# A change to a kernel

A Trainium2 kernel in raw Bass. Each change is traced through the code before it is run; then its result is given, and at the end why.

## The inputs

From the reference program:

~~~python
kernel_name = 'mk_decoder_preln_d2_seqx_r4_5e934d'
~~~

The reference program's inputs, by name, type and shape:

~~~text
x: float32 [8, 512, 256]
ctx_1024: float32 [8, 512, 256]
fside_BxSxS2_0: float32 [8, 512, 512]
mask_BxSxS2_ik1: int32 [8, 512, 512]
L0_attn_Wq: float32 [256, 256]
L0_attn_bq: float32 [256]
L0_attn_Wk: float32 [256, 256]
L0_attn_bk: float32 [256]
L0_attn_Wv: float32 [256, 256]
L0_attn_bv: float32 [256]
L0_attn_Wo: float32 [256, 256]
L0_attn_bo: float32 [256]
L0_xattn_w_q: float32 [256, 256]
L0_xattn_w_kv: float32 [512, 256]
L0_xattn_w_out: float32 [256, 256]
L0_xattn_b_out: float32 [256]
L0_ffn_w_gate: int32 [768, 256]
L0_ffn_w_up: int32 [768, 256]
L0_ffn_w_down: int32 [256, 768]
L1_attn_q_w: float32 [256, 256]
L1_attn_q_b: float32 [256]
L1_attn_kv_w: float32 [256, 512]
L1_attn_kv_b: float32 [512]
L1_attn_o_w: float32 [256, 256]
L1_attn_o_b: float32 [256]
L1_xattn_wq_k: float32 [256, 256]
L1_xattn_wq_b: float32 [256]
L1_xattn_wk_k: float32 [256, 256]
L1_xattn_wk_b: float32 [256]
L1_xattn_wv_k: float32 [256, 256]
L1_xattn_wv_b: float32 [256]
L1_xattn_wo_k: float32 [256, 256]
L1_xattn_wo_b: float32 [256]
L1_ffn_w1: float32 [1024, 256]
L1_ffn_w2: float32 [256, 1024]
~~~

## The kernel

This version passes the check below. Parts that the changes do not touch are left out, as marked.

~~~python
from contextlib import ExitStack
import numpy as np
import concourse.bass as bass
from concourse import mybir
from concourse.alu_op_type import AluOpType as ALU
ACT = mybir.ActivationFunctionType
AX = mybir.AxisListType
F32 = mybir.dt.float32
BF16 = mybir.dt.bfloat16
I32 = mybir.dt.int32
P = 128
B, S, D, H = 8, 512, 256, 16
DH = D // H
T = S // P
F = D // P
G = H // 4
# ... lines 17 to 19 left out
NPART = 6 * DH
R_POS = NPART
R_MAX = NPART + 2
# ... lines 23 to 25 left out
STACK = 48
RUNS = ((0, 3), (3, 2), (5, 1))
ISCALE = 1.0 / DH ** 0.5
NEG_CAUSAL = -float(2.0 ** 100)
NEG_MASK = 999292928.0 / ISCALE
MAGIC = 12582912.0
NW = 3
class Phase:
    def __init__(self, name, n, src, dst, causal=False, rope=False, cross=False, weighted=False):
        self.name, self.n, self.src, self.dst = name, n, src, dst
        self.causal, self.rope, self.cross, self.weighted = causal, rope, cross, weighted
        self.w = n % 2
    def q0(self, kt):
        return P * kt if self.causal else 0
    def keys(self, qt):
        return P * (qt + 1) if self.causal else S
class Step:
# ... lines 43 to 49 stand in the diff
    unit, new = step.unit, step.new
# ... lines 51 to 133 stand in the diff
        total = {}
        for t, step in enumerate(steps):
            for item in order_of(step):
                kind = item[0]
                keys = [kind] + ["ring"] * (kind in RING_ITEMS)
# ... lines 139 to 142 left out
    def ring(self, t, item):
        return self.n[(t, item)]["ring"]
    def count(self, t, item):
        return self.n[(t, item)][item[0]]
    def has(self, t, item):
        return (t, item) in self.n
# ... lines 149 to 151 left out
    nc.sync.sem_clear(range(numbers[0], numbers[-1] + 1))
    nc.all_engine_barrier()
class Attention:
# ... lines 155 to 161 stand in the diff
            return ctx.enter_context(nc.sbuf_tensor(f"{name}_g{group}", shape, dt))
        def ps(name, shape, dt):
            return ctx.enter_context(nc.psum_tensor(f"{name}_g{group}", shape, dt))
# ... lines 165 to 168 left out
        self.ident = sb("ident", [P, P], F32)
# ... lines 170 to 173 left out
        self.qs = sb("qs", [P, 2, H, S], BF16)
        self.ks = sb("ks", [P, 2, H, S], BF16)
        self.v = sb("v", [P, 2, T, H, 32], F32)
        self.probs = sb("probs", [P, 2, 4, S], F32)
# ... lines 178 to 181 left out
        self.ctxT = sb("ctxT", [P, F, S], F32)
        self.f32 = {"q": sb("q32", [P, F, S], F32), "k": sb("k32", [P, F, S], F32)}
        self.parts = {x: sb(f"parts_{x}", [P, 3, F, S], BF16) for x in "qk"}
# ... lines 185 to 189 left out
        self.mx = sb("mx", [P, 2, T, 4], F32)
# ... lines 191 to 194 left out
        self.inv = sb("inv", [P, T, 4], F32)
        self.o_norm = sb("o_norm", [P, T, D], F32)
        self.oT = sb("oT", [P, F, S], F32)
        if group == 0:
            self.cos = sb("cos", [P, S], F32)
# ... lines 200 to 212 stand in the diff
        self.sem = {name: ctx.enter_context(nc.semaphore(f"{name}_{group}")) for name in self.SEMS}
        self.setup_sem = [ctx.enter_context(nc.semaphore(f"setup{i}_{group}")) for i in range(3)]
    def setup(self, phases):
        nc, d, s = self.nc, self.dram, self.setup_sem
        loads, made, _ = s
        with nc.Block() as block:
            @block.sync
            def _(sp):
                n = 0
                def load(dst, src):
                    nonlocal n
                    sp.dma_start(dst, src).then_inc(loads, 16)
                    n += 16
# ... lines 226 to 233 left out
                load(self.tri_qk[:], d["mats"][1])
                load(self.tri_kq[:], d["mats"][2])
                load(self.diag[:], d["mats"][3])
# ... lines 237 to 254 stand in the diff
    def block(self, steps):
        nc = self.nc
        pl = Places(steps)
        with nc.Block() as block:
            @block.sync
            def _(sp):
                self.sync_program(sp, steps, pl)
            @block.gpsimd
            def _(pool):
                self.pool_program(pool, steps, pl)
            @block.scalar
            def _(act):
                self.act_program(act, steps, pl)
            @block.vector
            def _(dve):
                self.dve_program(dve, steps, pl)
            @block.tensor
            def _(pe):
                self.pe_program(pe, steps, pl)
        self.clear(self.sem.values())
    def fill_wait(self, pe, k):
        if k >= NW:
            pe.wait_ge(self.sem[f"free{k % NW}"], k // NW)
    def filled_wait(self, eng, k):
        eng.wait_ge(self.sem["filled"], k + 1)
    def freed(self, ins, k):
        ins.then_inc(self.sem[f"free{k % NW}"], 1)
    def taken_wait(self, eng, pl, t, item):
        if pl.has(t, item):
            k = pl.ring(t, item)
            eng.wait_ge(self.sem[f"free{k % NW}"], k // NW + 1)
    def pe_past(self, eng, pl, t, item):
        if pl.has(t, item):
            eng.wait_ge(self.sem["filled"], pl.ring(t, item) + 1)
    def sync_program(self, sp, steps, pl):
        d, s = self.dram, self.sem
        news = [t for t, st in enumerate(steps) if st.new]
        masks = 0
        y_n = 0
        g_n = [0] * T
        def load_x(t):
            sp.dma_start(self.xin[:], d[steps[t].new[0].src][steps[t].new[1]].rearrange("(t p) f -> p t f", p=P)).then_inc(s["x_in"], 16)
# ... lines 297 to 316 stand in the diff
                    ph, b, par = st.tail
                    self.taken_wait(sp, pl, t, ("out", 1))
                    sp.dma_start(d[ph.dst][b].rearrange("(t p) f -> p t f", p=P), self.xres[:, par]).then_inc(s["y_out"], 16)
# ... lines 320 to 328 left out
                elif kind == "stack":
# ... lines 330 to 333 left out
                    if self.units_before(steps, t):
                        sp.wait_ge(s["values_made"], self.units_before(steps, t))
                    stack = self.qs if x == "q" else self.ks
                    for run, (j, n) in enumerate(RUNS):
                        src = scr[0:n] if x == "q" else scr[run:run + 1].broadcast_to([n, DH, H, S])
                        sp.dma_start(stack[DH * j:DH * (j + n), par, :, :], src).then_inc(s[f"stack_{x}_in"], 16)
                elif kind == "mask_load":
                    ph, b, par = st.new
                    i = item[1]
                    if i == 0:
# ... lines 344 to 350 stand in the diff
                    n = news.index(t) + 1
                    sp.wait_ge(s["xn_made"], n)
                    sp.wait_ge(s["xres_made"], n)
# ... lines 354 to 357 left out
                elif kind == "negT":
                    ph, b, par = st.unit if item[1] == "unit" else st.new
                    n = pl.count(t, item)
                    self.taken_wait(sp, pl, t, item)
                    if n:
# ... lines 363 to 376 stand in the diff
            nctx = sum(steps[t].new[0].cross for t in news)
            if nctx:
# ... lines 379 to 386 stand in the diff
            sp.wait_ge(s["y_out"], 16 * y_n)
    def pool_program(self, pool, steps, pl):
        nc, s = self.nc, self.sem
        news = [t for t, st in enumerate(steps) if st.new]
        for t, st in enumerate(steps):
            for item in order_of(st):
                kind = item[0]
                if kind == "stats":
                    n = news.index(t)
                    pool.wait_ge(s["stats_made"], 2 * n + 2)
                    nc.gpsimd.tensor_scalar(self.veps[:], self.mv[:, :, 1], EPS, None, ALU.add).then_inc(s["eps_added"], 1)
                    pool.wait_ge(s["eps_added"], n + 1)
                    nc.gpsimd.tensor_tensor(self.rstd[:], self.veps[:], self.mhalf[:], ALU.pow).then_inc(s["rstd_made"], 1)
                elif kind == "xT" and item[1] == 1:
# ... lines 401 to 407 stand in the diff
                    nc.gpsimd.tensor_tensor(self.turned[:], self.turned[:], self.sin[:, None, :].broadcast_to([P, F, S]),
                                            ALU.mult).then_inc(s["rope_sin"], 1)
                elif kind == "cast1":
# ... lines 411 to 419 left out
                elif kind == "res":
                    ph, b, par = st.new
                    if st.tail:
                        pool.wait_ge(s["y_out"], 16 * sum(bool(q.tail) for q in steps[:t + 1]))
                    nc.gpsimd.tensor_tensor(self.xres[:, par], self.xin[:],
                                            self.bias_o[:, ph.w:ph.w + 1, :].broadcast_to([P, T, D]),
# ... lines 426 to 443 stand in the diff
        for t, st in enumerate(steps):
            for item in order_of(st):
                kind = item[0]
                if kind == "scores":
                    ph, b, par = st.unit
                    _, u, half = item
                    U = pl.count(t, item) // 2
                    q0 = ph.q0(u % T)
                    act.wait_ge(s["scores_made"], 2 * U + half + 1)
                    if U >= 2:
# ... lines 454 to 459 stand in the diff
                    g = item[1]
                    self.pe_past(act, pl, t, ("gather", g - 1, "unit") if g else ("gather", G - 1, "tail"))
                    nc.scalar.activation(self.o_sum[:], self.acc[:], ACT.Copy).then_inc(s["acc_saved"], 1)
                elif kind == "turn":
                    k = pl.ring(t, item)
                    self.filled_wait(act, k)
# ... lines 466 to 493 left out
                elif kind == "cast2":
                    n = pl.count(t, item)
                    act.wait_ge(s["part_made"], 2 * n + 1)
                    nc.scalar.activation(self.parts[item[1]][:, 1], self.f32[item[1]][:], ACT.Copy).then_inc(s["cast_made"], 1)
                elif kind == "mask":
                    par = st.new[2]
                    i = item[1]
                    act.wait_ge(s[f"mask_in{masks % 2}"], 16 * (masks // 2 + 1))
# ... lines 502 to 511 stand in the diff
                    k = pl.ring(t, item)
                    n = pl.count(t, item)
                    self.filled_wait(act, k)
# ... lines 515 to 520 left out
    def dve_program(self, dve, steps, pl):
        nc, s = self.nc, self.sem
        news = [t for t, st in enumerate(steps) if st.new]
        for t, st in enumerate(steps):
            for item in order_of(st):
# ... lines 526 to 535 left out
                    ins.then_inc(s["stats_made"], 1)
                elif kind == "norm":
                    n = news.index(t)
# ... lines 539 to 545 stand in the diff
                    ins.then_inc(s["xn_made"], 1)
                elif kind == "rope1":
                    n = pl.count(t, item)
                    x = self.f32[item[1]]
                    self.taken_wait(dve, pl, t, (item[1], 0))
                    self.taken_wait(dve, pl, t, (item[1], 1))
# ... lines 552 to 574 left out
                elif kind == "max":
                    _, who, h, qt = item
                    ph, b, par = st.unit if who == "unit" else st.new
                    k = pl.ring(t, item)
# ... lines 579 to 592 stand in the diff
                    n = pl.count(t, item)
                    for qt in range(T):
                        self.taken_wait(dve, pl, t, ("max", who, 4 * g + 3, qt))
# ... lines 596 to 598 left out
                    nc.vector.tensor_scalar(self.mp[:, pc, :, 0, :], self.mx[:, pc], -1.0, None, ALU.mult).then_inc(s["neg1_made"], 1)
# ... lines 600 to 607 left out
                elif kind == "gather":
                    g = item[1]
                    k = pl.ring(t, item)
                    n = pl.count(t, item)
                    bank = self.w[k % NW][:].rearrange("p (t h i) -> p t h i", t=T, i=32)
                    self.filled_wait(dve, k)
# ... lines 614 to 620 stand in the diff
                    self.freed(nc.vector.tensor_tensor(
                        self.o_norm[:, :, 64 * g:64 * g + 64].rearrange("p t (h i) -> p t h i", i=DH),
                        bank[:, :, :, 0:DH], self.inv[:, :, :, None].broadcast_to([P, T, 4, DH]), ALU.mult), k)
                elif kind == "out":
                    ph, b, par = st.tail
                    r = item[1]
                    k = pl.ring(t, item)
                    self.filled_wait(dve, k)
# ... lines 629 to 644 stand in the diff
        return sum(bool(q.new and q.new[0].weighted) for q in steps[:t + 1])
    def pe_program(self, pe, steps, pl):
        nc, s = self.nc, self.sem
        news = [t for t, st in enumerate(steps) if st.new]
        mm = nc.tensor.matmul
        for t, st in enumerate(steps):
            for item in order_of(st):
                kind = item[0]
                if kind in RING_ITEMS:
                    k = pl.ring(t, item)
                    bank = self.w[k % NW]
                if kind == "scores":
                    ph, b, par = st.unit
                    _, u, half = item
                    U = pl.count(t, item) // 2
                    g, kt = u // T, u % T
                    q0 = ph.q0(kt)
# ... lines 662 to 689 stand in the diff
                        if t and steps[t - 1].new:
                            pe.wait_ge(s["v_init"], news.index(t - 1) + 1)
# ... lines 692 to 710 stand in the diff
                    if who == "unit" or t:
                        at = (t, ("save", g)) if who == "unit" else (t - 1, ("save", g))
                        if pl.has(*at):
                            pe.wait_ge(s["acc_saved"], pl.count(*at) + 1)
                    self.fill_wait(pe, k)
                    for qt in range(T):
                        ins = nc.tensor.transpose(bank[:, qt * P:(qt + 1) * P], self.o_sum[:, qt * P:(qt + 1) * P], self.ident[:])
                    ins.then_inc(s["filled"], 1)
# ... lines 719 to 745 left out
                elif kind in ("q", "k", "v"):
# ... lines 747 to 755 left out
                    if kind == "v":
                        for j in range(2):
                            kt = 2 * item[1] + j
# ... lines 759 to 766 left out
                    ins.then_inc(s["filled"], 1)
                elif kind == "max":
                    _, who, h, qt = item
                    ph, b, par = st.unit if who == "unit" else st.new
                    if who == "new" and h == 0 and qt == 0:
# ... lines 772 to 779 stand in the diff
                             start=True, stop=not ph.causal)
                    if ph.causal:
                        ins = mm(bank[:, nk - P:nk], self.diag[:], self.tri_qk[:], start=False, stop=True)
                    ins.then_inc(s["filled"], 1)
                elif kind == "negT":
                    pe.wait_ge(s["neg_made"], pl.count(t, ("neg",) + item[1:]) + 1)
                    self.fill_wait(pe, k)
# ... lines 787 to 791 left out
    def run(self, phases):
# ... lines 793 to 795 left out
        def at(i):
# ... lines 797 to 799 left out
        for n, ph in enumerate(phases):
# ... lines 801 to 806 left out
FFN_NW = 8
class Ffn:
    def __init__(self, nc, ctx, dram, tag, src, dst, sems):
        self.nc, self.ctx, self.dram, self.tag, self.src, self.dst = nc, ctx, dram, tag, src, dst
        self.ident = self.sb("ident", [P, P], F32)
# ... lines 812 to 822 left out
        self.sem = {n: ctx.enter_context(nc.semaphore(f"{n}_{tag}")) for n in names}
    def sb(self, name, shape, dt):
        return self.ctx.enter_context(self.nc.sbuf_tensor(f"{name}_{self.tag}", shape, dt))
# ... lines 826 to 829 left out
        for t, item in order:
# ... lines 831 to 834 left out
    def count(self, t, item):
        return self.n[(t, item)][0]
    def ring(self, t, item):
        return self.n[(t, item)][1]
    def fill_wait(self, pe, k):
        if k >= FFN_NW:
            pe.wait_ge(self.sem[f"free{k % FFN_NW}"], k // FFN_NW)
    def freed(self, ins, k):
        ins.then_inc(self.sem[f"free{k % FFN_NW}"], 1)
    def filled_wait(self, eng, k):
        eng.wait_ge(self.sem["filled"], k + 1)
    def taken_wait(self, eng, t, item):
        if (t, item) in self.n:
            k = self.ring(t, item)
            eng.wait_ge(self.sem[f"free{k % FFN_NW}"], k // FFN_NW + 1)
    def pe_past(self, eng, t, item):
        if (t, item) in self.n:
            eng.wait_ge(self.sem["filled"], self.ring(t, item) + 1)
# ... lines 853 to 876 left out
        def load(b):
            sp.dma_start(self.xin[:, b % NX], d[self.src][b].rearrange("(t p) f -> p t f", p=P)).then_inc(s[f"x_in{b % NX}"], 16)
# ... lines 879 to 899 left out
        for qt in range(T):
# ... lines 901 to 903 left out
        for qt in range(T):
# ... lines 905 to 909 left out
        for qt in range(T):
# ... lines 911 to 913 left out
class GatedFfn(Ffn):
    SCALE = 1.0 / 127.0
    RING = ("xT", "gate", "up", "down")
# ... lines 917 to 927 left out
    def __init__(self, nc, ctx, dram):
        super().__init__(nc, ctx, dram, "gated", "y1", "y2", "cast_made part_made silu_made".split())
        sb = self.sb
# ... lines 931 to 940 left out
        self.setup_sem = [ctx.enter_context(nc.semaphore(f"setup{i}_gated")) for i in range(2)]
    def setup(self):
        nc, d = self.nc, self.dram
        loads, made = self.setup_sem
# ... lines 945 to 965 left out
        for t, item in order:
# ... lines 967 to 975 left out
        for t, item in order:
# ... lines 977 to 1000 left out
        return next(key for key, (c, _) in self.n.items() if key[1][0] == kind and c == n)
    def dve_program(self, dve, order):
        nc, s = self.nc, self.sem
        for t, item in order:
# ... lines 1005 to 1029 left out
        mm = nc.tensor.matmul
        for t, item in order:
# ... lines 1032 to 1062 left out
class TernaryFfn(Ffn):
    RING = ("xT", "hid", "hT", "out")
# ... lines 1065 to 1079 left out
    def __init__(self, nc, ctx, dram):
        super().__init__(nc, ctx, dram, "ternary", "y4", "out",
                         "xstat_made xmagic_made xq_made gelu_made hstat_made hmagic_made hq_made".split())
        sb = self.sb
# ... lines 1084 to 1104 left out
        self.setup_sem = [ctx.enter_context(nc.semaphore(f"setup{i}_ternary")) for i in range(4)]
    def setup(self):
        nc, d = self.nc, self.dram
        loads, made, chain, summed = self.setup_sem
# ... lines 1109 to 1145 left out
        for t, item in order:
# ... lines 1147 to 1157 left out
        for t, item in order:
# ... lines 1159 to 1182 left out
        return next(key for key, (c, _) in self.n.items() if key[1][0] == kind and c == n)
    def dve_program(self, dve, order):
        nc, s = self.nc, self.sem
        for t, item in order:
# ... lines 1187 to 1240 left out
    def pe_program(self, pe, order):
        nc, s = self.nc, self.sem
        mm = nc.tensor.matmul
        for t, item in order:
# ... lines 1245 to 1272 left out
            elif kind == "out":
                n = self.count(t, item)
                self.taken_wait(pe, t, ("hT", item[1]))
                self.fill_wait(pe, k)
                for h in range(NH1):
                    ins = mm(bank[:, 0:D], self.hqT[:, n % 2, h, :], self.w2[:, h, :], start=h == 0, stop=h == NH1 - 1)
            ins.then_inc(s["filled"], 1)
def program(nc, d):
# ... lines 1281 to 1290 stand in the diff
        with ExitStack() as ctx:
            Attention(nc, ctx, d, 1).run(c[:min(stages - 3, 2)])
    if stages >= 6:
# ... lines 1294 to 1304 left out
def constants():
# ... lines 1306 to 1308 left out
    mats = np.stack([eye, i[None, :] > i[:, None], i[:, None] > i[None, :], eye * NEG_CAUSAL, eye * NEG_MASK]).astype(bf)
# ... lines 1310 to 1313 left out
    slopes = np.zeros((2, 2, H, S), np.float32)
    slopes[1] = (np.arange(1, H + 1) / H / ISCALE)[None, :, None]
    return {"ident": eye, "mats": mats, "key_rows": key_rows.astype(bf), "slopes": slopes.astype(bf), "rope": rope_tables()}
def laid_out(i):
# ... lines 1318 to 1324 left out
    b = [[i[f"L0_attn_b{m}"] for m in "qkvo"],
         [none, none, none, i["L0_xattn_b_out"]],
         [i["L1_attn_q_b"], kv_b[:D], kv_b[D:], i["L1_attn_o_b"]],
# ... lines 1328 to 1335 stand in the diff
    return {k: c(v) for k, v in {**out, **constants()}.items()}
def kernel(**inputs):
    import concourse.bacc as bacc
# ... lines 1339 to 1350 left out
~~~

## The check

Each version is built for the chip and then run in the instruction-level simulator with its race detector on. The run must end, and the outputs must be finite and agree with the reference within bounds. A version can fail by a data race, a semaphore race, a deadlock, NaN or inf, wrong values, a read of memory that it has not written, or a refusal by the build. The simulator fills memory that was never written with NaN and refuses most reads of bytes that still belong to an earlier tile. The race detector takes semaphore waits and drains, with what follows from them, as order. Queue order serves between TensorE's matmuls and transposes, except in the row-tile case below; on another engine it does not order a compute instruction's write after an earlier compute instruction's read, whatever the distance. It also counts as data races, when nothing orders them, two engines on one PSUM bank and 32-partition quadrant, reads included; two matmuls from different row tiles of one tiling mode into one bank and quadrant; and two Pool instructions in which different Q7 cores both read or both write the same 16 partitions, the cores being counted from each operand's start partition. A wait on an engine's compute instruction covers its earlier compute instructions. Most reads of SBUF or PSUM bytes last written under another tensor's name are refused, padding included.

## Change 1, to the kernel above

~~~diff
--- before.py
+++ after.py
@@ -43,7 +43,28 @@
     def __init__(self, tail, unit, new):
         self.tail, self.unit, self.new = tail, unit, new
 EARLY_HEADS = 6
+POOL_HEADS = 1
 SLOTS = G * T
+TAIL_PLAN = {"gather": 0, "turn": 0.75, "out 0": 1.5, "out 1": 1.75}
+UNIT_PLAN = {"neg": 0.75, "negT": 1.25, "gather": 5.25}
+PLANS = {
+    "rope": {"stats": 0.25, "norm": 0.75, "xT": 1.25, "q": 2, "k": 2.25, "rope1 q": 2.75, "rope2 q": 3.5, "rope1 k": 3.5,
+             "cast1 q": 3.75, "rope2 k": 4.25, "cast2 q": 4.5, "cast1 k": 4.5, "send q": 5.25, "cast2 k": 5.25,
+             "stack q": 6, "send k": 6.25, "stack k": 7, "v 0": 6.25, "res": 6.75, "v 1": 7.25},
+    "plain": {"stats": 0.25, "norm": 0.75, "xT": 1.25, "q": 2, "k": 2.75, "cast1 q": 3, "cast2 q": 3.75, "cast1 k": 4,
+              "cast2 k": 4.75, "send q": 4.75, "stack q": 5.75, "send k": 5.75, "stack k": 6.75, "v 0": 6.25,
+              "res": 6.75, "v 1": 7.25},
+    "cross": {"stats": 0.25, "k": 0.5, "norm": 0.75, "xT": 1.25, "cast1 k": 1.5, "q": 2, "cast2 k": 2.25, "send k": 3,
+              "cast1 q": 3.25, "stack k": 3.75, "cast2 q": 4, "send q": 5, "stack q": 6, "v 0": 6.25, "res": 6.75,
+              "v 1": 7.25},
+}
+PLANS["weighted"] = dict(PLANS["cross"])
+MASK_PLAN = {"mask_load": 3.0, "mask": 4.5, "step": 0.75}
+def expand(name):
+    kind, *rest = name.split()
+    if kind in ("turn", "xT", "q", "k"):
+        return [(kind, m) for m in range(2)]
+    return [(kind, *(int(r) if r.isdigit() else r for r in rest))]
 def max_items(who, h):
     return [("max", who, h, qt) for qt in range(T)]
 def order_of(step):
@@ -51,83 +72,62 @@
     side = [[] for _ in range(4 * SLOTS + 4)]
     maxima = [[] for _ in range(SLOTS + 1)]
     def put(at, *items):
-        side[int(4 * at)] += items
+        side[min(int(4 * at), 4 * SLOTS - 1)] += items
     def search(who, h, slot):
         maxima[slot] += max_items(who, h)
         if h % 4 == 3:
-            put(slot + 0.75, ("neg", who, h // 4))
-            put(slot + (0.75 if slot == SLOTS - 1 else 1.25), ("negT", who, h // 4))
+            put(slot + UNIT_PLAN["neg"], ("neg", who, h // 4))
+            put(slot + UNIT_PLAN["negT"], ("negT", who, h // 4))
     if unit:
-        for h in range(EARLY_HEADS, H):
-            search("unit", h, h - EARLY_HEADS)
+        if not unit[0].weighted:
+            for h in range(EARLY_HEADS, H):
+                search("unit", h, h - EARLY_HEADS)
         for g in range(G - 1):
-            put(T * g + 5.25, ("gather", g, "unit"))
+            put(T * g + UNIT_PLAN["gather"] + unit[0].weighted, ("gather", g, "unit"))
     if step.tail:
-        put(0, ("gather", G - 1, "tail"))
-        put(0.75, ("turn", 0), ("turn", 1))
-        put(1.5, ("out", 0))
-        put(1.75, ("out", 1))
+        for name, at in TAIL_PLAN.items():
+            put(at, *([("gather", G - 1, "tail")] if name == "gather" else expand(name)))
     if new:
         ph = new[0]
-        put(0.25, ("stats",))
-        put(0.75, ("norm",))
-        put(1.25, ("xT", 0), ("xT", 1))
-        put(2.0, ("q", 0), ("q", 1))
-        if ph.cross:
-            put(0.5, ("k", 0), ("k", 1))
-            put(1.5, ("cast1", "k"))
-            put(2.25, ("cast2", "k"))
-            put(3.0, ("send", "k"))
-            put(3.25, ("cast1", "q"))
-            put(3.75, ("stack", "k"))
-            put(4.0, ("cast2", "q"))
-            put(5.0, ("send", "q"))
-            put(6.0, ("stack", "q"))
-        elif ph.rope:
-            put(2.25, ("k", 0), ("k", 1))
-            put(2.75, ("rope1", "q"))
-            put(3.5, ("rope2", "q"), ("rope1", "k"))
-            put(3.75, ("cast1", "q"))
-            put(4.25, ("rope2", "k"))
-            put(4.5, ("cast2", "q"), ("cast1", "k"))
-            put(5.25, ("send", "q"), ("cast2", "k"))
-            put(6.0, ("stack", "q"))
-            put(6.25, ("send", "k"))
-            put(7.0, ("stack", "k"))
+        plan = PLANS["rope" if ph.rope else "weighted" if ph.weighted else "cross" if ph.cross else "plain"]
+        for name, at in plan.items():
+            put(at, *expand(name))
+        if ph.weighted:
+            for i in range(T):
+                put(MASK_PLAN["mask_load"] + MASK_PLAN["step"] * i, ("mask_load", i))
+                put(MASK_PLAN["mask"] + MASK_PLAN["step"] * i, ("mask", i))
         else:
-            put(2.75, ("k", 0), ("k", 1))
-            put(3.0, ("cast1", "q"))
-            put(3.75, ("cast2", "q"))
-            put(4.0, ("cast1", "k"))
-            put(4.75, ("send", "q"), ("cast2", "k"))
-            put(5.75, ("stack", "q"), ("send", "k"))
-            put(6.75, ("stack", "k"))
-        put(6.25, ("v", 0))
-        put(6.75, ("res",))
-        put(7.25, ("v", 1))
-        if ph.weighted:
-            for i in range(2 * T):
-                put(3.0 + 0.75 * i, ("mask_load", i))
-                put(4.5 + 0.75 * i, ("mask", i))
-        for h in range(EARLY_HEADS):
-            search("new", h, SLOTS - EARLY_HEADS + h)
+            for h in range(EARLY_HEADS):
+                search("new", h, SLOTS - EARLY_HEADS + h)
     items = []
+    if unit and unit[0].weighted:
+        side += [[]] * 4
+        for u in range(SLOTS + 2):
+            if u < SLOTS:
+                items += [("wscores", u, 0), ("wscores", u, 1)] + side[4 * u] + [("wscores", u, 2), ("wscores", u, 3)]
+                items += [("wexp", u), ("weigh", u)]
+            else:
+                items += side[4 * u]
+            turned = [("trans", u - 1, j) for j in (2, 3, 1, 0)] if 1 <= u <= SLOTS else []
+            items += turned[:2]
+            if u >= 2:
+                items.append(("values", u - 2))
+                if (u - 2) % T == T - 1:
+                    items.append(("save", (u - 2) // T))
+            items += side[4 * u + 1] + side[4 * u + 2] + turned[2:] + side[4 * u + 3]
+        return items
     for u in range(SLOTS + 1):
         m = maxima[u]
-        weighted = unit and unit[0].weighted
-        if weighted and u >= 1:
-            items.append(("weigh", u - 1))
         scores = [[("scores", u, half)] if unit and u < SLOTS else [] for half in range(2)]
         values = []
         if unit and u >= 1:
             values.append(("values", u - 1))
             if (u - 1) % T == T - 1:
                 values.append(("save", (u - 1) // T))
-        early = 4 if weighted else 3
         items += scores[0] + m[:1] + side[4 * u] + scores[1] + m[1:2] + side[4 * u + 1]
-        items += m[2:early] + side[4 * u + 2] + values + m[early:] + side[4 * u + 3]
+        items += m[2:3] + side[4 * u + 2] + values + m[3:] + side[4 * u + 3]
     return items
-RING_ITEMS = ("gather", "turn", "out", "max", "negT", "xT", "q", "k", "v")
+RING_ITEMS = ("gather", "turn", "out", "max", "negT", "xT", "q", "k", "v", "trans")
 class Places:
     def __init__(self, steps):
         self.n = {}
@@ -155,7 +155,8 @@
     SEMS = ("x_in ctx_in stats_made rstd_made eps_added xn_made xres_made v_init filled free0 free1 free2 "
             "rope_turned rope_sin rope_cos rope_made cast_made part_made parts_q_out parts_k_out stack_q_in stack_k_in scores_made "
             "probs_made values_made acc_saved inv_made neg1_made neg2_made neg3_made neg_made max_rows_in y_out "
-            "mask_in0 mask_in1 mask_made g_in0 g_in1 g_in2 g_in3 pool_weighed dve_weighed slope_in").split()
+            "mask_in0 mask_in1 mask_made g_in0 g_in1 g_in2 g_in3 pool_weighed "
+            "wscores_made wmax_made wneg_made wexp_made").split()
     def __init__(self, nc, ctx, dram, group):
         self.nc, self.dram, self.group = nc, dram, group
         def sb(name, shape, dt):
@@ -200,13 +201,14 @@
             self.sin = sb("sin", [P, S], F32)
             self.turned = sb("turned", [P, F, S], F32)
         else:
-            self.ones_right = sb("ones_right", [P, 32], F32)
-            self.diag2 = sb("diag2", [P, P], BF16)
             self.gT = sb("gT", [P, T, S], F32)
-            self.maskT = sb("maskT", [P, 2, T, S], BF16)
+            self.gq = sb("gq", [P, T, S], F32)
             self.mneg = sb("mneg", [P, 2, T, S], BF16)
+            self.wmx = sb("wmx", [P, 2, 4], F32)
+            self.wneg = sb("wneg", [P, 2, 4], F32)
+            self.sums = sb("sums", [P, 2, T, H], F32)
+            self.pT = sb("pT", [P, 4, S], F32)
             self.mask_raw = self.xn[:].rearrange("p t f -> p (t f)").bitcast(I32).rearrange("p (a c) -> p a c", a=2)
-            self.wprobs = sb("wprobs", [P, 4, S], F32)
         self.e = [ps(f"e{i}", [P, 2, S], F32) for i in range(2)]
         self.acc = ps("acc", [P, S], F32)
         self.w = [ps(f"w{i}", [P, S], F32) for i in range(NW)]
@@ -237,18 +239,13 @@
                 if self.group == 0:
                     load(self.cos[:], d["rope"][0])
                     load(self.sin[:], d["rope"][1])
-                else:
-                    load(self.diag2[:], d["mats"][4])
                 for par in range(2):
                     load(self.ks[R_POS:K_ALL, par, :, :], d["key_rows"])
-                    load(self.qs[R_POS:R_MAX, par, :, :], d["slopes"][0])
+                    load(self.qs[R_POS:R_MAX, par, :, :], d["slopes"][self.group])
                 sp.wait_ge(loads, n)
             @block.vector
             def _(dve):
                 nc.vector.memset(self.mhalf[:], -0.5).then_inc(made, 1)
-                if self.group == 1:
-                    nc.vector.memset(self.ones_right[:, 0:16], 0.0).then_inc(made, 1)
-                    nc.vector.memset(self.ones_right[:, 16:32], 1.0).then_inc(made, 1)
         self.clear(s)
     def clear(self, sems):
         clear_all(self.nc, sems)
@@ -297,20 +294,20 @@
         def load_ctx(t):
             if steps[t].new[0].cross:
                 sp.dma_start(self.ctxT[:], d["ctxT"][steps[t].new[1]].rearrange("(f p) c -> p f c", p=P)).then_inc(s["ctx_in"], 16)
+        def load_g(b, qt):
+            q = slice(qt * P, (qt + 1) * P)
+            sp.dma_start(self.gq[:, qt, :], d["g"][b, q, :]).then_inc(s[f"g_in{qt}"], 16)
+            sp.dma_start(self.gT[:, :, q], d["gT"][b][:, q].rearrange("(k p) c -> p k c", p=P)).then_inc(s[f"g_in{qt}"], 16)
+            g_n[qt] += 1
         for t, st in enumerate(steps):
             if news and t == news[0]:
                 load_x(t)
                 load_ctx(t)
             if st.new:
                 ph, b, par = st.new
-                if self.group == 1:
-                    if self.units_before(steps, t):
-                        sp.wait_ge(s["values_made"], self.units_before(steps, t))
-                    sp.dma_start(self.qs[R_POS:R_MAX, par, :, :], d["slopes"][1 if ph.n == 2 else 0]).then_inc(s["slope_in"], 16)
-            if st.unit and st.unit[0].weighted and not (t and steps[t - 1].unit[0].weighted):
-                for kt in range(T):
-                    sp.dma_start(self.gT[:, kt, :], d["gT"][st.unit[1], kt * P:(kt + 1) * P, :]).then_inc(s[f"g_in{kt}"], 16)
-                    g_n[kt] += 1
+                if ph.weighted and not (st.unit and st.unit[0].weighted):
+                    for qt in range(T):
+                        load_g(b, qt)
             for item in order_of(st):
                 kind = item[0]
                 if kind == "out" and item[1] == 1:
@@ -344,7 +341,7 @@
                         self.pe_past(sp, pl, t, ("xT", 1))
                     if masks >= 2:
                         sp.wait_ge(s["mask_made"], masks - 1)
-                    src = (d["maskT"] if i < 4 else d["mask"])[b, (i % 4) * P:(i % 4 + 1) * P, :]
+                    src = d["mask"][b, i * P:(i + 1) * P, :]
                     sp.dma_start(self.mask_raw[:, masks % 2, :], src).then_inc(s[f"mask_in{masks % 2}"], 16)
                     masks += 1
                 elif kind == "res" and t + 1 in news:
@@ -363,14 +360,12 @@
                         sp.wait_ge(s["max_rows_in"], 16 * n)
                     g = item[2]
                     sp.dma_start(self.qs[R_MAX:R_MAX + 3, par, 4 * g:4 * g + 4, :], self.mrows[:, n % 2, :]).then_inc(s["max_rows_in"], 16)
-                elif kind == "values" and st.unit[0].weighted and item[1] >= 12 and t + 1 < len(steps) \
-                        and steps[t + 1].unit and steps[t + 1].unit[0].weighted:
-                    kt = item[1] - 12
-                    U = pl.count(t, ("weigh", item[1]))
-                    sp.wait_ge(s["pool_weighed"], U + 1)
-                    sp.wait_ge(s["dve_weighed"], U + 1)
-                    sp.dma_start(self.gT[:, kt, :], d["gT"][steps[t + 1].unit[1], kt * P:(kt + 1) * P, :]).then_inc(s[f"g_in{kt}"], 16)
-                    g_n[kt] += 1
+                elif kind == "values" and st.unit[0].weighted and item[1] >= 12 and st.new:
+                    u = item[1]
+                    sp.wait_ge(s["pool_weighed"], pl.count(t, ("weigh", u)) + 1)
+                    for j in range(POOL_HEADS, 4):
+                        self.taken_wait(sp, pl, t, ("trans", u, j))
+                    load_g(st.new[1], u - 12)
         tot = pl.total
         if news:
             sp.wait_ge(s["x_in"], 16 * len(news))
@@ -379,8 +374,9 @@
                 sp.wait_ge(s["ctx_in"], 16 * nctx)
             sp.wait_ge(s["stack_q_in"], STACK * len(news))
             sp.wait_ge(s["stack_k_in"], STACK * len(news))
-            if self.group == 1:
-                sp.wait_ge(s["slope_in"], 16 * len(news))
+            for qt in range(T):
+                if g_n[qt]:
+                    sp.wait_ge(s[f"g_in{qt}"], 32 * g_n[qt])
         if tot.get("negT"):
             sp.wait_ge(s["max_rows_in"], 16 * tot["negT"])
         if y_n:
@@ -401,7 +397,7 @@
                     ph, b, par = st.new
                     if self.units_before(steps, t):
                         pool.wait_ge(s["values_made"], self.units_before(steps, t))
-                    nc.gpsimd.memset(self.v[:, par, :, :, 16:32], 0.0 if ph.weighted else 1.0).then_inc(s["v_init"], 1)
+                    nc.gpsimd.memset(self.v[:, par, :, :, 16:32], 1.0).then_inc(s["v_init"], 1)
                 elif kind == "rope1":
                     n = pl.count(t, item)
                     pool.wait_ge(s["rope_turned"], n + 1)
@@ -426,18 +422,17 @@
                                             ALU.add).then_inc(s["xres_made"], 1)
                 elif kind == "weigh":
                     u = item[1]
-                    U = pl.count(t, item)
-                    kt = u % T
-                    pool.wait_ge(s["probs_made"], 2 * (self.units_before(steps, t) + u) + 1)
-                    pool.wait_ge(s[f"g_in{kt}"], 16 * self.g_loads(steps, t))
-                    if U:
-                        pool.wait_ge(s["values_made"], self.units_before(steps, t) + u)
-                    nc.gpsimd.tensor_tensor(self.wprobs[:, 0:2, :], self.probs[:, u % 2, 0:2, :],
-                                            self.gT[:, kt:kt + 1, :].broadcast_to([P, 2, S]), ALU.mult).then_inc(s["pool_weighed"], 1)
+                    pool.wait_ge(s["wexp_made"], 4 * pl.count(t, item) + POOL_HEADS)
+                    self.g_wait(pool, steps, t, u % T)
+                    pr = self.probs[:, u % 2, 0:POOL_HEADS, :]
+                    nc.gpsimd.tensor_tensor(pr, pr, self.gq[:, u % T:u % T + 1, :].broadcast_to([P, POOL_HEADS, S]),
+                                            ALU.mult).then_inc(s["pool_weighed"], 1)
     def units_before(self, steps, t):
         return 16 * sum(bool(q.unit) for q in steps[:t])
-    def g_loads(self, steps, t):
-        return sum(bool(q.unit and q.unit[0].weighted) for q in steps[:t + 1])
+    def g_wait(self, eng, steps, t, qt):
+        n = self.masked(steps, t - 1) if t else 0
+        if n:
+            eng.wait_ge(self.sem[f"g_in{qt}"], 32 * n)
     def act_program(self, act, steps, pl):
         nc, s = self.nc, self.sem
         masks = 0
@@ -454,6 +449,26 @@
                         act.wait_ge(s["values_made"], U - 1)
                     nc.scalar.activation(self.probs[:, u % 2, 2 * half:2 * half + 2, q0:S], self.e[half][:, :, q0:S],
                                          ACT.Exp, scale=ISCALE).then_inc(s["probs_made"], 1)
+                elif kind == "wexp":
+                    ph, b, par = st.unit
+                    u = item[1]
+                    U = pl.count(t, item)
+                    g, qt = u // T, u % T
+                    act.wait_ge(s["wneg_made"], U + 1)
+                    if U >= 2:
+                        pt, pu = (t, u - 2) if u >= 2 else (t - 1, u + SLOTS - 2)
+                        self.pe_past(act, pl, pt, ("trans", pu, 0))
+                    elif self.units_before(steps, t):
+                        act.wait_ge(s["values_made"], self.units_before(steps, t))
+                    for j in range(4):
+                        nc.scalar.activation(self.probs[:, u % 2, j, :], self.e[j // 2][:, j % 2, :], ACT.Exp,
+                                             bias=self.wneg[:, u % 2, j:j + 1], scale=ISCALE,
+                                             accum_out=self.sums[:, par, qt, 4 * g + j:4 * g + j + 1]).then_inc(s["wexp_made"], 1)
+                elif kind == "trans" and item[2] < POOL_HEADS:
+                    k = pl.ring(t, item)
+                    self.filled_wait(act, k)
+                    self.pT_wait(act, steps, t, item[1])
+                    self.freed(nc.scalar.activation(self.pT[:, item[2], :], self.w[k % NW][:], ACT.Copy), k)
                 elif kind == "save":
                     n = pl.count(t, item)
                     act.wait_ge(s["values_made"], pl.count(t, ("values", 4 * item[1] + 3)) + 1)
@@ -502,10 +517,7 @@
                     raw = self.mask_raw[:, masks % 2, :]
                     if i == 0 and self.units_before(steps, t):
                         act.wait_ge(s["values_made"], self.units_before(steps, t))
-                    if i < 4:
-                        ins = nc.scalar.activation(self.maskT[:, par, i, :], raw, ACT.Copy, bias=-1.0)
-                    else:
-                        ins = nc.scalar.activation(self.mneg[:, par, i - 4, :], raw, ACT.Copy, bias=-NEG_MASK, scale=NEG_MASK)
+                    ins = nc.scalar.activation(self.mneg[:, par, i, :], raw, ACT.Copy, bias=-NEG_MASK, scale=NEG_MASK)
                     ins.then_inc(s["mask_made"], 1)
                     masks += 1
                 elif kind == "negT":
@@ -539,7 +551,7 @@
                     dve.wait_ge(s["rstd_made"], n + 1)
                     self.pe_past(dve, pl, t - 1, ("xT", 1))
                     if t and self.masked(steps, t - 1):
-                        dve.wait_ge(s["mask_made"], 8 * self.masked(steps, t - 1))
+                        dve.wait_ge(s["mask_made"], 4 * self.masked(steps, t - 1))
                     for qt in range(T):
                         ins = nc.vector.tensor_scalar(self.xn[:, qt, :], self.xin[:, qt, :], self.mv[:, qt, 0:1],
                                                       self.rstd[:, qt:qt + 1], ALU.subtract, ALU.mult)
@@ -579,14 +591,7 @@
                     bank = self.w[k % NW]
                     place = (h // 4) % 2
                     self.filled_wait(dve, k)
-                    if ph.weighted:
-                        if who == "new":
-                            dve.wait_ge(s["mask_made"], 8 * self.masked(steps, t))
-                        ins = nc.vector.tensor_tensor_reduce(bank[:], bank[:], self.mneg[:, par, qt, :], 1.0, -3.0e38,
-                                                             ALU.add, ALU.max, self.mx[:, place, qt, h % 4:h % 4 + 1])
-                    else:
-                        ins = nc.vector.tensor_reduce(self.mx[:, place, qt, h % 4:h % 4 + 1], bank[:, 0:ph.keys(qt)],
-                                                      AX.X, ALU.max)
+                    ins = nc.vector.tensor_reduce(self.mx[:, place, qt, h % 4:h % 4 + 1], bank[:, 0:ph.keys(qt)], AX.X, ALU.max)
                     self.freed(ins, k)
                 elif kind == "neg":
                     _, who, g = item
@@ -614,7 +619,9 @@
                     if n:
                         pk = self.gather_rings(pl)[n - 1]
                         dve.wait_ge(s[f"free{pk % NW}"], pk // NW + 1)
-                    nc.vector.reciprocal(self.inv[:], bank[:, :, :, 16]).then_inc(s["inv_made"], 1)
+                    ph, b, par = st.unit if item[2] == "unit" else st.tail
+                    sums = self.sums[:, par, :, 4 * g:4 * g + 4] if ph.weighted else bank[:, :, :, 16]
+                    nc.vector.reciprocal(self.inv[:], sums).then_inc(s["inv_made"], 1)
                     dve.wait_ge(s["inv_made"], n + 1)
                     if g == 0:
                         self.pe_past(dve, pl, t, ("turn", 1))
@@ -629,16 +636,32 @@
                     self.freed(nc.vector.tensor_tensor(
                         self.xres[:, par, 2 * r:2 * r + 2, :], self.w[k % NW][:].rearrange("p (t f) -> p t f", t=2),
                         self.xres[:, par, 2 * r:2 * r + 2, :], ALU.add), k)
-                elif kind == "weigh":
+                elif kind == "wscores":
+                    ph, b, par = st.unit
+                    _, u, j = item
+                    dve.wait_ge(s["wscores_made"], pl.count(t, item) + 1)
+                    if u == 0 and j == 0 and t and self.masked(steps, t - 1):
+                        dve.wait_ge(s["mask_made"], 4 * self.masked(steps, t - 1))
+                    e = self.e[j // 2][:, j % 2, :]
+                    nc.vector.tensor_tensor_reduce(e, e, self.mneg[:, par, u % T, :], 1.0, -3.0e38, ALU.add, ALU.max,
+                                                   self.wmx[:, u % 2, j:j + 1]).then_inc(s["wmax_made"], 1)
+                elif kind == "wexp":
+                    U = pl.count(t, item)
+                    dve.wait_ge(s["wmax_made"], 4 * U + 4)
+                    nc.vector.tensor_scalar(self.wneg[:, item[1] % 2], self.wmx[:, item[1] % 2], -ISCALE, None,
+                                            ALU.mult).then_inc(s["wneg_made"], 1)
+                elif kind == "trans" and item[2] >= POOL_HEADS:
+                    k = pl.ring(t, item)
                     u = item[1]
-                    U = pl.count(t, item)
-                    kt = u % T
-                    dve.wait_ge(s["probs_made"], 2 * (self.units_before(steps, t) + u) + 2)
-                    dve.wait_ge(s[f"g_in{kt}"], 16 * self.g_loads(steps, t))
-                    if U:
-                        dve.wait_ge(s["values_made"], self.units_before(steps, t) + u)
-                    nc.vector.tensor_tensor(self.wprobs[:, 2:4, :], self.probs[:, u % 2, 2:4, :],
-                                            self.gT[:, kt:kt + 1, :].broadcast_to([P, 2, S]), ALU.mult).then_inc(s["dve_weighed"], 1)
+                    self.filled_wait(dve, k)
+                    self.pT_wait(dve, steps, t, u)
+                    self.g_wait(dve, steps, t, u % T)
+                    self.freed(nc.vector.tensor_tensor(
+                        self.pT[:, item[2], :].rearrange("p (k q) -> p k q", k=T), self.w[k % NW][:].rearrange("p (k q) -> p k q", k=T),
+                        self.gT[:, :, u % T * P:(u % T + 1) * P], ALU.mult), k)
+    def pT_wait(self, eng, steps, t, u):
+        if self.units_before(steps, t) + u:
+            eng.wait_ge(self.sem["values_made"], self.units_before(steps, t) + u)
     def gather_rings(self, pl):
         return sorted(pl.ring(t, it) for (t, it) in pl.n if it[0] == "gather")
     def masked(self, steps, t):
@@ -662,28 +685,53 @@
                     at = (t - 1, ("negT", "new", g)) if 4 * g + 3 < EARLY_HEADS else (t, ("negT", "unit", g))
                     if kt == 0 and pl.has(*at):
                         pe.wait_ge(s["max_rows_in"], 16 * (pl.count(*at) + 1))
-                    if u == 0 and ph.weighted and t and self.masked(steps, t - 1):
-                        pe.wait_ge(s["mask_made"], 8 * self.masked(steps, t - 1))
                     if U:
                         pe.wait_ge(s["probs_made"], 2 * (U - 1) + half + 1)
                     for hh in range(2):
                         h = 4 * g + 2 * half + hh
                         out = self.e[half][:, hh, :]
-                        more = ph.weighted or ph.causal
+                        more = ph.causal
                         ins = mm(out[:, q0:S], self.ks[0:K_ALL, par, h, kt * P:(kt + 1) * P],
                                  self.qs[0:K_ALL, par, h, q0:S], start=True, stop=not more)
                         if ph.causal:
                             ins = mm(out[:, q0:q0 + P], self.diag[:], self.tri_kq[:], start=False, stop=True)
-                        if ph.weighted:
-                            ins = mm(out, self.diag2[:], self.maskT[:, par, kt, :], start=False, stop=True)
                     ins.then_inc(s["scores_made"], 1)
+                elif kind == "wscores":
+                    ph, b, par = st.unit
+                    _, u, j = item
+                    n = pl.count(t, item)
+                    h, qt = 4 * (u // T) + j, u % T
+                    if u == 0 and j == 0 and t and steps[t - 1].new:
+                        for x in "qk":
+                            pe.wait_ge(s[f"stack_{x}_in"], STACK * (news.index(t - 1) + 1))
+                    if n >= 4:
+                        pe.wait_ge(s["wexp_made"], n - 3)
+                    elif self.units_before(steps, t):
+                        pe.wait_ge(s["probs_made"], 2 * self.units_before(steps, t))
+                    mm(self.e[j // 2][:, j % 2, :], self.qs[0:NPART, par, h, qt * P:(qt + 1) * P], self.ks[0:NPART, par, h, :],
+                       start=True, stop=True).then_inc(s["wscores_made"], 1)
+                elif kind == "trans":
+                    _, u, j = item
+                    n = pl.count(t, ("wexp", u))
+                    if j < POOL_HEADS:
+                        pe.wait_ge(s["pool_weighed"], n + 1)
+                    else:
+                        pe.wait_ge(s["wexp_made"], 4 * n + j + 1)
+                    self.fill_wait(pe, k)
+                    for kt in range(T):
+                        ins = nc.tensor.transpose(bank[:, kt * P:(kt + 1) * P], self.probs[:, u % 2, j, kt * P:(kt + 1) * P], self.ident[:])
+                    ins.then_inc(s["filled"], 1)
                 elif kind == "values":
                     ph, b, par = st.unit
                     u = item[1]
                     U = pl.count(t, item)
                     g, kt = u // T, u % T
                     q0 = ph.q0(kt)
-                    pe.wait_ge(s["probs_made"], 2 * U + 2)
+                    if ph.weighted:
+                        for j in range(4):
+                            self.taken_wait(pe, pl, t, ("trans", u, j))
+                    else:
+                        pe.wait_ge(s["probs_made"], 2 * U + 2)
                     if u == 0:
                         self.taken_wait(pe, pl, t - 1, ("v", 0))
                         self.taken_wait(pe, pl, t - 1, ("v", 1))
@@ -692,19 +740,16 @@
                     if kt == 0 and U >= 4:
                         pe.wait_ge(s["acc_saved"], U // T)
                     if ph.weighted:
-                        n = pl.count(t, ("weigh", u))
-                        pe.wait_ge(s["pool_weighed"], n + 1)
-                        pe.wait_ge(s["dve_weighed"], n + 1)
-                    for hh in range(4):
-                        out = self.acc[32 * hh:32 * hh + 32, q0:S]
-                        vh = self.v[:, par, kt, 4 * g + hh, :]
-                        if ph.weighted:
-                            mm(out, self.ones_right[:], self.probs[:, u % 2, hh, q0:S], start=kt == 0, stop=False,
-                               tile_position=(0, 32 * hh))
-                            ins = mm(out, vh, self.wprobs[:, hh, q0:S], start=False, stop=kt == T - 1, tile_position=(0, 32 * hh))
-                        else:
-                            ins = mm(out, vh, self.probs[:, u % 2, hh, q0:S], start=kt == 0, stop=kt == T - 1,
-                                     tile_position=(0, 32 * hh))
+                        q = slice(kt * P, (kt + 1) * P)
+                        for key in range(T):
+                            for hh in range(4):
+                                ins = mm(self.acc[32 * hh:32 * hh + 32, q], self.v[:, par, key, 4 * g + hh, :],
+                                         self.pT[:, hh, key * P:(key + 1) * P], start=key == 0, stop=key == T - 1,
+                                         tile_position=(0, 32 * hh))
+                    else:
+                        for hh in range(4):
+                            ins = mm(self.acc[32 * hh:32 * hh + 32, q0:S], self.v[:, par, kt, 4 * g + hh, :],
+                                     self.probs[:, u % 2, hh, q0:S], start=kt == 0, stop=kt == T - 1, tile_position=(0, 32 * hh))
                     ins.then_inc(s["values_made"], 1)
                 elif kind == "gather":
                     g, who = item[1], item[2]
@@ -772,8 +817,6 @@
                         n = news.index(t) + 1
                         pe.wait_ge(s["stack_q_in"], STACK * n)
                         pe.wait_ge(s["stack_k_in"], STACK * n)
-                        if self.group == 1:
-                            pe.wait_ge(s["slope_in"], 16 * n)
                     self.fill_wait(pe, k)
                     nk = ph.keys(qt)
                     ins = mm(bank[:, 0:nk], self.qs[0:K_MAX, par, h, qt * P:(qt + 1) * P], self.ks[0:K_MAX, par, h, 0:nk],
@@ -1281,10 +1324,11 @@
     a = [Phase("rotary", 0, "x", "y0", causal=True, rope=True), Phase("cross", 1, "y0", "y1", cross=True)]
     c = [Phase("alibi", 2, "y2", "y3", causal=True), Phase("weighted", 3, "y3", "y4", cross=True, weighted=True)]
     stages = d.pop("stages", 6)
-    if stages >= 1:
+    first = d.pop("first", 0)
+    if stages >= 1 and first < 1:
         with ExitStack() as ctx:
             Attention(nc, ctx, d, 0).run(a[:min(stages, 2)])
-    if stages >= 3:
+    if stages >= 3 and first < 1:
         with ExitStack() as ctx:
             GatedFfn(nc, ctx, d).run()
     if stages >= 4:
@@ -1328,8 +1372,8 @@
          [i[f"L1_xattn_w{m}_b"] for m in "qkvo"]]
     w, b = ([[v[..., ORDER] if m < 2 else v for m, v in enumerate(x)] for x in y] for y in (w, b))
     b = np.stack([np.stack(x) for x in b])
-    out = {"x": i["x"], "ctxT": i["ctx_1024"].transpose(0, 2, 1), "gT": i["fside_BxSxS2_0"].transpose(0, 2, 1),
-           "mask": i["mask_BxSxS2_ik1"], "maskT": i["mask_BxSxS2_ik1"].transpose(0, 2, 1),
+    out = {"x": i["x"], "ctxT": i["ctx_1024"].transpose(0, 2, 1), "g": i["fside_BxSxS2_0"], "gT": i["fside_BxSxS2_0"].transpose(0, 2, 1),
+           "mask": i["mask_BxSxS2_ik1"],
            "w_attn": np.stack([np.stack(x) for x in w]), "b_attn": b, "b_col": b[:, :2].reshape(4, 2, F, P).transpose(0, 1, 3, 2),
            "w_gate": i["L0_ffn_w_gate"].T, "w_up": i["L0_ffn_w_up"].T, "w_down": i["L0_ffn_w_down"].T,
            "w1": i["L1_ffn_w1"].T, "w2": i["L1_ffn_w2"].T}
~~~

### Trace

1. Hunks in order.
- Plan tables replace the literal `put` slots. `put` now caps at index 63. A weighted unit gets its own item list (`wscores`, `wexp`, `weigh`, `trans`, `values`, `save`), and `trans` joins the ring.
- SEMS: `dve_weighed` and `slope_in` go; `wscores_made`, `wmax_made`, `wneg_made` and `wexp_made` come.
- Buffers: `ones_right`, `diag2`, `maskT` and `wprobs` go; `gq`, `wmx`, `wneg`, `sums` and `pT` come.
- Setup: slopes are chosen by group, and the `ones_right` memsets go.
- Sync: `load_g` is added, mask loads are halved, slope loads go, and `g_in` is drained at the end.
- Pool: `v` is padded with 1.0, and `weigh` multiplies head 0 in place.
- ACT: `wexp`, the head-0 `trans` copy, and only `mneg` from `mask`.
- DVE: `wscores`, `wexp`, `trans`, and `sums` in `gather`.
- PE: `wscores`, `trans`, and a new weighted `values`.
- Program and layout: `first`, `g`.

2. Plans. `expand("q")` gives ("q",0),("q",1); "rope1 q" gives ("rope1","q"); "v 0" gives ("v",0). Rope slots match the old literals in order. In "plain", at 4.75, `cast2 k` now precedes `send q`; one belongs to ACT and Pool and the other to the sync queue, and both inputs come from earlier items. The cap sends only indices above 63 to 63, and `neg` is appended before `negT`, so the old special case holds.

3. Weighted list. `side` has 68 entries plus 4, and u runs 0..17, so index 71 exists. `trans` 0..15 falls at u=1..16 and `values` 0..15 at u=2..17. `save` g is at slot 4g+5 and `gather` g at 4g+6.25, so the PE wait on `acc_saved` looks back. `values` 4g+4 is at slot 4g+6, after the save.

4. Score banks. Is a bank of `e` rewritten too early? PE writes bank n%4 under `pe.wait_ge(s["wexp_made"], n - 3)`: n=4 needs 1, the exp of n=0; n=7 needs 4. For n<4 it waits `probs_made` at 2*units_before; after one alibi unit in the block that is 32, all its exps. DVE waits `wscores_made` n+1, and ACT waits `wneg_made` U+1, behind `wmax_made` 4U+4. PE, DVE and ACT thus take each bank in turn.

5. The small tiles, as queue order does not cover a DVE write after a read. `wmx[:, u % 2]` is rewritten at u+2. That write waits on a wscores matmul which waited for an exp of u+1, which waited for `wneg_made` past u. The read at u is therefore ordered. `wneg[:, u % 2]` is rewritten at U after `wscores_made` of head 3, whose matmul needed `wexp_made` 4U, covering every exp of U-1 and earlier. Ordered as well.

6. `probs`. ACT rewrites parity u%2 after `pe_past` of ("trans", u-2, 0). The list order is 2,3,1,0, so head 0 is last. For u=0 or 1 in a later unit the key is (t-1, 14 or 15), which exists. For the first two it waits for all alibi `values_made`. Pool changes head 0 after `wexp_made` 4n+1, and PE transposes it after `pool_weighed` n+1; heads 1..3 use 4n+j+1.

7. `pT` and a possible deadlock. The DVE item `trans(u-1,2)` waits for `values(u-2)`, which stands later in the list. Can PE get there? PE first fills ring places K and K+1, needing K-3 and K-2 freed. Those belong to items before `trans(u-1,2)` in the consumers' queues. `values(u-2)` needs `taken_wait` on `trans(u-2, 0..3)`, all a slot earlier. So PE issues it, and DVE then proceeds. A ring item at K+3 comes only after `values`. At u'=0 the wait is 16 times earlier units, met by the previous step's last `values`. With three banks the cycle does not close.

8. Ring semaphores. For `trans`, `free{k % NW}` is now raised by ACT for head 0 and by DVE otherwise. Fill k waits for k//3, and its consumer waits for `filled`, so increments on one bank come strictly in succession.

9. Accumulation. `acc[32hh.., q]` with `start=key == 0`: start clears bits over the bank and that quadrant. Within a quadrant, one q block finishes its four keys before the next starts, so cleared bits only belong to finished columns, whose data stays. The four heads lie in different quadrants with one row tile, 128 rows. ACT's `save` reads after the fourth `values`.

10. Values. `pT[:, j, kt*P + q]` holds keys on partitions; `gT[:, k, q]` is loaded with keys on partitions, so the DVE product matches. Head 0 uses `gq[:, qt, :]`, queries on partitions. Weighting follows the row sum, as before with `ones_right`. `mneg` is (mask-1)*NEG_MASK, scale ISCALE, with bias -ISCALE*max. Contraction over NPART=96 rows omits the position and maximum rows, so alibi slopes left in `qs` do no harm.

11. `sums`. Written by ACT `accum_out`; gather reads after `filled`, whose transposes wait `acc_saved`, later on ACT than those exps. Parity separates adjacent batches; the rewrite comes two steps later, behind many chained waits. The ScalarE page of the Trainium skill grants an accumulator output beside pointer bias, so the form is legal. Group 0 never evaluates `self.sums`.

12. `gq`/`gT` loads. The first weighted `new` without a weighted unit loads all four qt, 32 on each `g_in`. Its unit one step later waits 32*masked(t-1)=32. During that unit, u=12..15 reload qt 0..3 after `pool_weighed` and `taken_wait` on heads 1..3 of u, the last readers. The end drain then waits 64 on each `g_in`. It uses `g_n`. Both DMAs sharing a semaphore are awaited in full.

13. Masks. Four per step: load 2 waits `mask_made` 1, load 3 waits 2; `mask` 0 and 1 are listed before them. `norm` and the first DVE `wscores` use 4*masked(t-1). `mneg[par]` is rewritten after `values_made` of earlier units, which covers DVE's reads through the chain.

14. Stacks. The early wait formerly in `max` moves to `wscores` u=0, waiting 48*(index+1). The next stacks follow from that step's `q` and `k`, issued by PE afterwards, so no later DMA's increments can fill the count.

15. Space and legality. Removed: 128+256+8192+8192=16768 bytes; added: 8192+32+32+512+8192=16960, so growth is 192; the total cannot be formed. `tensor_tensor_reduce` has one PSUM input, as the old form had. DVE `trans` reads one PSUM and one SBUF tensor. Pool touches SBUF only. The new `trans` transposes are fp32. Two more semaphores per group are small. The DRAM declaration of "g" lies in lines left out.

16. Weighing. No step yields a fault. The riskiest new access is the DVE/ACT write of `pT` against PE's read of the preceding slot; `eng.wait_ge(self.sem["values_made"], self.units_before(steps, t) + u)` closes it, and step 7 shows it does not deadlock. Remaining doubt lies in unseen lines and total space. The forecast is that the version will pass.

Verdict before the run: it passes the check (chance of passing: 82 in 100).

### Result

The version passed the check.

## Why change 1 passed

A near version deadlocked:

~~~text
DeadlockException: Deadlock detected!
simulate(): machine quiescent with 21 timeline(s) still parked — deadlock:
  Core 0: PE waits for ACT, ACT waits for PE.
  The program has branches, so an instruction said to be still to come may never run.
  Core 0: PE is stuck at I-14598 (Matmult, kernel.py:805): free0_1 (Sem180) is 30 and must be >= 31. ACT I-13171 (Activation, kernel.py:471) would add 1, but comes 25 instructions after I-13138, where ACT is stuck; 96 more instructions would add to it.
[cut]
~~~

From that version to this one:

~~~diff
--- before.py
+++ after.py
@@ -110,10 +110,10 @@
                 items += side[4 * u]
             turned = [("trans", u - 1, j) for j in (2, 3, 1, 0)] if 1 <= u <= SLOTS else []
-            items += turned[:2] + side[4 * u + 1]
+            items += turned[:2]
             if u >= 2:
                 items.append(("values", u - 2))
                 if (u - 2) % T == T - 1:
                     items.append(("save", (u - 2) // T))
-            items += side[4 * u + 2] + turned[2:] + side[4 * u + 3]
+            items += side[4 * u + 1] + side[4 * u + 2] + turned[2:] + side[4 * u + 3]
         return items
     for u in range(SLOTS + 1):
~~~

The easiest place to break is the order of the weighted unit's item list against the ring's three banks. `trans(u-1, 2)` and `trans(u-1, 3)` take places K and K+1. DVE frees them only after `pT_wait`, which needs `values(u-2)`. PE's fill of K+3 waits for K, so PE must issue `values(u-2)` first. The rule comes from `fill_wait`, `pT_wait` and `NW = 3`.

The passing list puts `values` before `side[4 * u + 1]`. The near version emitted `turned[:2] + side[4 * u + 1]` first. At u=6 that side slot holds `gather` 0 (4·0+5.25+1) and `v 0` (6.25), as K+2 and K+3. PE then waits at `v 0` for `trans(5, 2)`, which waits for `values(4)`, still behind `v 0` on PE.

The message fits: PE is stuck at a matmul on `free0_1`, 30 against 31. It names an ACT copy as an instruction that would add 1, among 97 in all, and reports a PE–ACT cycle. By the code DVE frees `trans(5, 2)`, so the DVE link and the choice of `v 0` are likely, not named. The differing lines only move `side[4 * u + 1]`.

On a chip. No chip run of this version is shown, and a pass in the simulator leaves that open.

The trace in hindsight. Step 7 decided it: "A ring item at K+3 comes only after `values`" is the very order the near version lacked. It stated this in general and did not name `gather` 0 and `v 0` at u=6, the pair that shares a side slot there. Step 15 left the total SBUF space and the DRAM declaration of "g" open on left-out lines; the pass settles that the build accepts both.

To carry over. When work that needs ring banks is interleaved with consumers waiting on a later PE instruction, count the ring places PE must fill before that instruction: with three banks, the fourth place counted from the first blocked one must come after it.
